# A change to a kernel

A Trainium2 kernel in raw Bass. Each change is traced through the code before it is run; then its result is given, and at the end why.

## The inputs

From the reference program:

~~~python
kernel_name = 'mk_gps_d1_gnn_r8_a1f707'
~~~

The reference program's inputs, by name, type and shape:

~~~text
x: float32 [1250, 512]
src: int32 [40000]
dst: int32 [40000]
edge_attr_20: float32 [40000, 20]
edge_attr_3: float32 [40000, 3]
edge_weight: float32 [40000]
L0_gnn_W_in2f_s: float32 [128, 128]
L0_gnn_W_in2f_v: float32 [128, 128]
L0_gnn_Wf1: float32 [20, 128]
L0_gnn_bf1: float32 [128]
L0_gnn_Wf2: float32 [128, 768]
L0_gnn_bf2: float32 [768]
L0_gnn_W1_s: float32 [256, 128]
L0_gnn_W1_v: float32 [256, 128]
L0_gnn_W2_s: float32 [128, 128]
L0_gnn_W2_v: float32 [128, 128]
L0_mix_Wq: float32 [512, 512]
L0_mix_bq: float32 [512]
L0_mix_Wk: float32 [512, 512]
L0_mix_bk: float32 [512]
L0_mix_Wv: float32 [512, 512]
L0_mix_bv: float32 [512]
L0_mix_Wo: float32 [512, 512]
L0_mix_bo: float32 [512]
L0_mix_gamma: float32 [512]
L0_mix_beta: float32 [512]
L0_ffn_router_w: float32 [8, 512]
L0_ffn_w_gate: float32 [8, 512, 1024]
L0_ffn_w_up: float32 [8, 512, 1024]
L0_ffn_w_down: float32 [8, 1024, 512]
~~~

## The kernel

This version passes the check below. Parts that the changes do not touch are left out, as marked.

~~~python
from contextlib import ExitStack
import concourse.bass as bass
from concourse import mybir
import numpy as np
F32 = mybir.dt.float32
BF16 = mybir.dt.bfloat16
I32 = mybir.dt.int32
U32 = mybir.dt.uint32
ALU = mybir.AluOpType
ACT = mybir.ActivationFunctionType
AX = mybir.AxisListType
P = 128
N, D = 1250, 512
NC_, CR = 10, 125
DJ = D // P
# ... lines 16 to 25 left out
GC = FG * QC
NF = -(-NQ // FG)
W = 32
NG = -(-N // P)
TS = P // W
NB = NG * TS
# ... lines 32 to 35 left out
NS = 4 * TS
# ... lines 37 to 39 left out
SCOLS = -(-SMAX // P)
# ... lines 41 to 43 left out
R = 20
# ... lines 45 to 48 left out
GR = 16
GT = P // GR
ZG = -(-(NB + 1) * GT // P)
# ... lines 52 to 54 left out
EX, HID = 8, 1024
# ... lines 56 to 63 left out
COLS = [(0, 500), (500, 500), (1000, 250)]
BIG = 3.0e38
C_ID, C_TRI, C_IOTA = 0, P, 2 * P
C_REV = C_IOTA + NB
C_ONE = C_REV + EX
C_TILE = C_ONE + P
NKEEP = C_TILE + SCOLS
# ... lines 71 to 78 left out
def constants():
# ... lines 80 to 90 left out
    for d in range(ZI):
# ... lines 92 to 95 left out
        own = p % GT if d < ZG else p % GR
# ... lines 97 to 103 left out
class Chain:
    def __init__(self, eng, sem):
        self.eng, self.sem, self.n = eng, sem, 0
    def __call__(self, ins):
        self.n += 1
        ins.then_inc(self.sem, 1)
        self.eng.wait_ge(self.sem, self.n)
def gps_layer(nc, t, out):
    ctx = ExitStack()
    with ctx:
        def sb(name, shape, dt=F32):
            return ctx.enter_context(nc.sbuf_tensor(name, shape, dt))
        def sem(name):
            return ctx.enter_context(nc.semaphore(name))
# ... lines 118 to 122 left out
        psum = ctx.enter_context(nc.psum_tensor("psum", [P, 8 * 512], F32))
        bank = [psum[:, i * 512:(i + 1) * 512] for i in range(8)]
        const = sb("const", [P, NKEEP])
        ident = const[:, C_ID:C_ID + P]
        xrow = sb("xrow", [P, NC_, D])
        stats = sb("stats", [P, NC_, 6])
        mv = sb("mv", [P, NC_, 2])
        rstd = sb("rstd", [P, NC_])
        small = sb("small", [P, 4])
        st_group = sb("st_group", [1, SCOLS * P], I32)
# ... lines 133 to 138 stand in the diff
        bias = sb("bias", [P, D])
        wf2 = sb("wf2", [P, D])
        w_in = sb("w_in", [P, 2, P])
        w1 = sb("w1", [P, 4, P])
        w2 = sb("w2", [P, 2, P])
        routw = sb("routw", [P, DJ, EX])
        passed = sem("passed")
        def wait_alone(eng, s, value):
            eng.wait_ge(s, value)
            eng.sem_inc(passed, 1)
# ... lines 149 to 154 left out
        with ExitStack() as inner:
            def sbi(name, shape, dt=F32):
                return inner.enter_context(nc.sbuf_tensor(name, shape, dt))
# ... lines 158 to 169 left out
            place = sbi("place", [P, EK], I32)
            tri_b, sel_b, col_b = sbi("tri_b", [P, P], BF16), sbi("sel_b", [P, NB], BF16), sbi("col_b", [P, P + NB - 1], BF16)
            cnt_i, nt, off, end = sbi("edges_i", [P, 1], I32), sbi("nt", [P, 1]), sbi("off", [P, 1]), sbi("end", [P, 1])
            diag = sbi("diag", [P // 2, 3, NB])
            picked = sbi("picked", [P, ZI, NB])
# ... lines 175 to 180 stand in the diff
            spread = sbi("spread", [P, TS, NG])
            tb = sbi("tb", [P, TS + 1, SCOLS])
# ... lines 183 to 185 left out
            rsq, rn, rc = sbi("rsq", [P, GC, 3]), sbi("rn", [P, 2, GC]), sbi("rc", [P, GC])
# ... lines 187 to 201 left out
            qT = spare[:, 0:DJ * N].rearrange("p (m n) -> p m n", m=DJ)
            ke = spare[:, DJ * N:DJ * N + 2 * D].rearrange("p (a d) -> p a d", a=2)
            kt_ = sbi("kt_", [P, 2, D])
            kvb = sbi("kvb", [P, DJ, P + 2])
            zeros = xT[:].rearrange("p m n -> p (m n)")[:, 0:GR * RECW]
            qe, tab, y, ao = ke, ke, ks, kt_
            aoT = vs[:].rearrange("p a g d -> p (a g d)")[:, 0:2 * DJ * CR].rearrange("p (a j n) -> p a j n", a=2, j=DJ)
            member_s, cast_s, col_mm, counted, tile_mm, based, diag_s, row_mm = (sem(n_) for n_ in (
                "member_done", "constants_cast", "counts_mm", "tiles_counted", "tile_starts_mm", "bases_done", "diagonals", "rows_mm"))
# ... lines 211 to 225 stand in the diff
            k_mm, v_mm, k_biased, v_rows, k_exp, ks_rows, kv_mm, kvb_s = (sem(n_) for n_ in (
# ... lines 227 to 234 stand in the diff
            PB, TQ = (bank[0], bank[1], bank[2], bank[4]), bank[3]
            TAB = (bank[0], bank[1], bank[2], bank[4], bank[5])
            RING = len(PB)
            POS_AT = {u: range((u - 1) * 4, u * 4) for u in range(1, 11)}
# ... lines 239 to 250 stand in the diff
            PROJ_END = max(PROJ_AT) + 1
            KEYS_IN, ZEROS_OUT, QUERIES_IN = 6, 8, 16
            assert PROJ_END <= NQ
            with nc.Block() as block:
                @block.sync
                def _(sp):
# ... lines 257 to 260 left out
                    sp.dma_start(to_i[:, 0:EF], main("src")).then_inc(load_s, 16)
                    sp.wait_ge(cleared, 1)
                    sp.dma_start(to_i[:ELAST, EF:EK], last("src")).then_inc(load_s, 16)
                    sp.dma_start(sconst[:], t["consts"][:, NKEEP:]).then_inc(load_c, 16)
                    sp.dma_start(const[:], t["consts"][:, 0:NKEEP]).then_inc(load_c, 16)
# ... lines 266 to 349 left out
                def _(pe):
                    def quad(u):
# ... lines 352 to 356 left out
                        if u >= 2:
                            pe.wait_ge(x_read, u - 1)
                        nc.tensor.matmul(HP[u % 2][:, 0:k_ * P // W], fT[:k_, g % 2, u % FG, :], wf1[:k_, 0:k_ * P // W], start=True, stop=True).then_inc(quad_mm, 1)
                    def turn_edges(g):
                        pe.wait_ge(one_done, g + 1)
                        if g >= 1:
                            pe.wait_ge(f_done, g)
# ... lines 364 to 366 left out
                        ins.then_inc(raw_turned, 1)
                    def position(n_, b, c0, c1):
                        if n_ >= RING:
                            pe.wait_ge(pos_read, n_ - RING + 1)
                        nc.tensor.matmul(PB[n_ % RING][:, 0:c1 - c0], tri_b[:], member[:, b, c0:c1], start=True, stop=False)
                        nc.tensor.matmul(PB[n_ % RING][:, 0:c1 - c0], sel_b[:, b:b + 1].to_broadcast([P, P]), base[:, c0:c1],
                                         start=False, stop=True).then_inc(pos_mm, 1)
                    def turn_x(c):
# ... lines 375 to 381 stand in the diff
                            src = xn[:CR, c, 0:P] if j == 0 else xn[:CR, c, P + j - 1:D:3]
                            ins = nc.tensor.transpose(bank[c % 2][:, j * CR:(j + 1) * CR], src, const[:CR, C_ID:C_ID + CR])
                        ins.then_inc(pe_s, 1)
                    def table_rows(c):
                        pe.wait_ge(turned_copied, c + 1)
                        if c == 0:
                            pe.wait_ge(load_w, 16 * 2)
                        if c >= 1:
                            pe.wait_ge(table_copied, c)
# ... lines 391 to 393 left out
                        ins.then_inc(table_mm, 1)
# ... lines 395 to 400 stand in the diff
                            ins = nc.tensor.matmul(bank[c % 2][:CR, :], xT[:, j, c * CR:(c + 1) * CR], wk[:, j, :],
                                                   start=(j == 0), stop=(j == DJ - 1))
                        ins.then_inc(k_mm, 1)
                    def values(c):
                        if c == 0:
                            pe.wait_ge(table_copied, NC_)
# ... lines 407 to 412 left out
                    def kv_sums(c):
                        pe.wait_ge(v_rows, c + 1)
                        pe.wait_ge(ks_rows, c + 1)
                        for g in range(DJ):
                            ins = nc.tensor.matmul(bank[4 + g // 2][:, (g % 2) * 256:(g % 2) * 256 + P + 1], ks[:CR, c % 2, g * P:(g + 1) * P],
                                                   vs[:CR, c % 2, g, 0:P + 1], start=(c == 0 and g % 2 == 0), stop=(c == NC_ - 1),
                                                   skip_group_check=True)
                        ins.then_inc(kv_mm, 1)
                    def queries(i):
                        m, n0, nn = QS[i]
# ... lines 423 to 466 left out
                    nc.tensor.matmul(bank[MM][:, 320:321], sconst[:, C_TRI2 - NKEEP:C_TRI2 - NKEEP + P], nt[:], start=True, stop=True).then_inc(tile_mm, 1)
                    pe.wait_ge(diag_s, 1)
                    nc.tensor.matmul(bank[MM][:, 328:328 + 3 * NB], const[:P // 2, C_ONE:C_ONE + P], diag[:].rearrange("p a b -> p (a b)"),
                                     start=True, stop=True).then_inc(row_mm, 1)
# ... lines 471 to 475 left out
                    for u in range(NQ):
                        if u:
                            quad(u)
                        if u % FG == 2 and u // FG + 1 < NF:
# ... lines 480 to 488 stand in the diff
                            ins.then_inc(tabs_mm, 1)
                        if u in TURN_AT:
                            turn_x(TURN_AT[u])
                        if u - 1 in TURN_AT:
                            table_rows(TURN_AT[u - 1])
                        if u in K_AT:
                            keys(K_AT[u])
                        if u in V_AT:
# ... lines 497 to 507 left out
                        if u - 1 in PROJ_AT:
# ... lines 509 to 518 stand in the diff
                        if g >= 2:
                            act.wait_ge(quad_mm, (g - 1) * FG)
                        n_ = min(FG, NQ - g * FG)
                        if g == NF - 1:
                            nc.scalar.copy(fT[:W, g % 2, n_ - 1, :], TQ[:W, (n_ - 1) * P:n_ * P])
                            n_ -= 1
                        nc.scalar.copy(fT[:, g % 2, 0:n_, :], TQ[:, 0:n_ * P].rearrange("p (i e) -> p i e", e=P)).then_inc(f_done, 1)
                    def softplus(u):
                        n_ = P * min(QC, EK - u * QC)
                        x, l = HP[u % 2][:, 0:n_], soft[:, u % 2, 0:n_]
                        act.wait_ge(quad_mm, u + 1)
                        if u >= 2:
# ... lines 531 to 540 stand in the diff
                        if c == 0:
                            act.wait_ge(zeroed, 16 * ZI)
                            act.wait_ge(zeros_out, 16 * (NBLK - MINBLK))
                        nc.scalar.copy(xT[:, :, c * CR:(c + 1) * CR],
                                       bank[c % 2][:, 0:DJ * CR].rearrange("p (j n) -> p j n", j=DJ)).then_inc(turned_copied, 1)
                    def copy_table(c):
# ... lines 547 to 549 left out
                        nc.scalar.mul(tab[:CR, c % 2, :], bank[2][:CR, :], float(P) ** -0.5).then_inc(table_copied, 1)
                    def key_exp(c):
                        act.wait_ge(k_biased, c + 1)
                        if c < 2:
# ... lines 554 to 561 stand in the diff
                        act.wait_ge(q_biased, i + 1)
                        if i < 2:
                            act.wait_ge(ks_rows, NC_)
# ... lines 565 to 572 stand in the diff
                        if c >= 2:
                            act.wait_ge(p_mm, c - 1)
                        if c == 0:
                            act.wait_ge(kv_mm, NC_)
                        nc.scalar.copy(aoT[:, c % 2, :, :], bank[2][:, 0:DJ * CR].rearrange("p (j n) -> p j n", j=DJ)).then_inc(o_turned, 1)
# ... lines 578 to 585 stand in the diff
                    nc.scalar.copy(col_b[:], sconst[:, C_COL - NKEEP:C_COL - NKEEP + P + NB - 1])
                    nc.scalar.copy(tri_b[:], const[:, C_TRI:C_TRI + P])
                    nc.scalar.copy(sel_b[:], sconst[:, C_SEL - NKEEP:C_SEL - NKEEP + NB]).then_inc(cast_s, 1)
                    lengths(0)
                    copy_edges(0)
                    for u in range(NQ + 1):
# ... lines 592 to 594 left out
                            lengths(u // FG + 1)
                        if u % FG == 2 and u // FG + 1 < NF:
# ... lines 597 to 604 stand in the diff
                        if u - 1 in TURN_AT:
                            copy_table(TURN_AT[u - 1])
                        if u in K_AT:
                            key_exp(K_AT[u])
# ... lines 609 to 615 left out
                def _(dve):
                    link = Chain(dve, chain)
                    def weights_a(g):
# ... lines 619 to 621 left out
                        nc.vector.memset(r[:, 0:n_, RONE], 1.0).then_inc(one_done, 1)
# ... lines 623 to 636 left out
                    def equal(u):
                        iota = const[:, C_IOTA:C_IOTA + W].unsqueeze(1)
# ... lines 639 to 643 left out
                    def record(u):
# ... lines 645 to 649 left out
                        dve.wait_ge(eq_done, u + 1)
                        if u % FG == 0:
                            dve.wait_ge(cc_done, u // FG + 1)
                        nc.vector.tensor_tensor(r[:, :, RO:RDST].rearrange("p j (v w) -> p j v w", v=4),
                                                eq[:, u % 2, 0:n_].unsqueeze(2).to_broadcast([P, n_, 4, W]),
                                                cc[:, u // FG % 2, u % FG * QC:u % FG * QC + n_, :].unsqueeze(3).to_broadcast([P, n_, 4, W]), ALU.mult).then_inc(hot_done, 1)
                        dve.wait_ge(quad_ln, u + 1)
                        nc.vector.scalar_tensor_tensor(r[:, :, 0:P], HP[u % 2][:, 0:n_ * P].rearrange("p (j f) -> p j f", j=n_), 0.0,
                                                       soft[:, u % 2, 0:n_ * P].rearrange("p (j f) -> p j f", j=n_),
                                                       ALU.max, ALU.add).then_inc(x_read, 1)
                    def position(n_, b, c0, c1):
                        dve.wait_ge(pos_mm, n_ + 1)
                        if n_ >= 2:
# ... lines 663 to 673 stand in the diff
                        link(nc.vector.tensor_scalar(passes[:], cnt_i[0:1, 0:1], (NS // TS).bit_length() - 1, None, ALU.arith_shift_right))
                        link(nc.vector.tensor_tensor(tile1[:], ng, first[:].unsqueeze(2).to_broadcast([P, NG, TS]), ALU.add))
                        link(nc.vector.tensor_scalar(tile0[:].rearrange("p g j -> p (g j)"), nrow[:, 1, :], 1.0 / P, None, ALU.mult))
                        link(nc.vector.tensor_tensor(tile0[:], tile0[:], first[:].unsqueeze(2).to_broadcast([P, NG, TS]), ALU.subtract))
                        for j in range(SCOLS):
                            s = const[:, C_TILE + j:C_TILE + j + 1].to_broadcast([P, NG])
# ... lines 680 to 719 left out
                    def query_bias(i):
                        m, n0, nn = QS[i]
                        dve.wait_ge(q_mm, i + 1)
                        nc.vector.tensor_scalar(qT[:, m, n0:n0 + nn], bank[i % 2][:, 0:nn], bq[:, m:m + 1], None, ALU.add).then_inc(q_biased, 1)
                    def query_rows(i):
                        m, n0, nn = QS[i]
# ... lines 726 to 814 left out
                    for u in range(NQ + 1):
# ... lines 816 to 825 left out
                        if u - 1 in POS_AT and u not in POS_AT:
                            dve.wait_ge(pos_read, 2 * NB)
# ... lines 828 to 834 left out
                        if u == ROOT_AT:
# ... lines 836 to 838 left out
                            nc.vector.tensor_scalar(rstd[:CR, :], mv[:CR, :, 1], EPS, None, ALU.add).then_inc(var_ready, 1)
                            link(nc.vector.memset(kvb[:], 0.0))
                            link(nc.vector.memset(vs[:], 1.0))
                        if u in NORM_AT:
                            dve.wait_ge(root_done, 1)
# ... lines 844 to 849 stand in the diff
                            dve.wait_ge(tabs_mm, 1)
                            for j in range(TS):
                                nc.vector.tensor_copy(st_tile[:, j, :], TAB[j][0:1, 0:SCOLS * P])
                            nc.vector.tensor_scalar(st_group[:], TAB[TS][0:1, 0:SCOLS * P], float(NG - 1), None, ALU.min).then_inc(tabs_done, 1)
                        if u in K_AT:
                            keys(K_AT[u])
                            constants_in(K_AT[u])
                        if u in V_AT:
# ... lines 858 to 873 left out
        shared = w_ctx.enter_context(nc.sbuf_tensor("shared", [P, max(3 * DJ * HID, NG * 8 * P)], F32))
# ... lines 875 to 880 left out
        with ExitStack() as agg_ctx:
            agg = shared[:, 0:NG * 8 * P].rearrange("p (g c) -> p g c", g=NG)
            with ExitStack() as edge_ctx:
                def sbe(name, shape, dt=F32):
# ... lines 885 to 899 stand in the diff
                    return eng.value_load(passes[0:1, 0:1], min_val=MINIT, max_val=MAXIT)
                with nc.Block() as block:
                    @block.sync
                    def _(sp):
                        n = n_passes(sp)
                        def load(u, st):
                            for j in range(TS):
                                tile = sp.value_load(st_tile[0:1, j, bass.ds(st, 1)], min_val=0, max_val=NT - 1)
                                sp.dma_start(er[:, u, j, :], edge_list[bass.ds(tile * P, P), :]).then_inc(rec_in[u], 16)
                        for u in range(NU - 1):
                            load(u, u)
                        with sp.Fori(0, n) as it:
                            for u in range(NU):
                                wait_alone(sp, summed, it * NU + (u + 2))
                                load((u + NU - 1) % NU, it * NU + (u + NU - 1))
                        for u in range(NU):
                            wait_alone(sp, rec_in[u], n * (16 * TS) + (16 * TS if u < NU - 1 else 0))
                    @block.gpsimd
                    def _(pool):
# ... lines 919 to 927 left out
                        with pool.Fori(0, n) as it:
                            for k in range(NS):
                                k7 = k + G - 1
                                if k7 % TS == 0:
                                    wait_alone(pool, rec_in[(k7 // TS) % NU], it * (16 * TS) + 16 * TS * (1 + k7 // NS))
                                wait_alone(pool, made, it * (2 * NS) + (2 * k + 1))
                                gather(k7 % NS)
                        for k in range(G):
                            wait_alone(pool, gathered[k], n * (16 * NS // G) + (16 if k < G - 1 else 0))
                    @block.scalar
                    def _(act):
                        n = n_passes(act)
                        def copy_hidden(u, st):
                            act.wait_ge(turned_h, st + 1)
                            act.wait_ge(w_mm, st * TS + TS)
                            nc.scalar.copy(hT[:, u % 2, :], TP[u % 2][:]).then_inc(h_done, 1)
                        def seed(k, q):
# ... lines 945 to 962 stand in the diff
                        def messages(k, q, st, landed):
                            m, w, g = msg[:, k % (2 * TS)], WP[k % TS], gat[:, k % G, :]
                            dve.wait_ge(w_mm, q + (2 * TS + 1))
                            dve.wait_ge(gathered[k % G], landed)
                            dve.wait_ge(summed, st + 1)
                            nc.vector.tensor_tensor(m[:, 0:8:7, :], g[:, 0:P].unsqueeze(1).to_broadcast([P, 2, P]),
                                                    w[:, 0:2 * P].rearrange("p (a f) -> p a f", a=2), ALU.mult).then_inc(made, 1)
                            nc.vector.tensor_tensor(m[:, 1:7, :].rearrange("p (a i) f -> p a i f", a=2),
# ... lines 971 to 991 stand in the diff
                        def turn_hidden(u, st, landed):
                            pe.wait_ge(rec_in[u], landed)
# ... lines 994 to 1003 stand in the diff
                            pe.wait_ge(made, st * (2 * TS) + 2 * TS)
# ... lines 1005 to 1040 stand in the diff
                        sp.dma_start(w[0][:], view[:, 0:nj, :]).then_inc(w_in_s[0], 16)
# ... lines 1042 to 1066 stand in the diff
                sT = sbn("sT", [P, N])
                vT = sbn("vT", [P, 3, N])
# ... lines 1069 to 1092 left out
                with nc.Block() as block:
# ... lines 1094 to 1106 left out
                    def _(pe):
                        def layer(k):
                            n0, nn = COLS[k]
# ... lines 1110 to 1160 left out
                    def _(act):
                        nc.scalar.preload_act_table_set("natural_log_exp_and_others")
                        def layer(k):
                            n0, nn = COLS[k]
# ... lines 1165 to 1202 left out
                    def _(dve):
                        link = Chain(dve, nchain)
                        nc.vector.memset(zero_i[:], 0).then_inc(zero_done, 1)
                        def soft(k):
                            n0, nn = COLS[k]
# ... lines 1208 to 1292 left out
        with ExitStack() as inner:
            def sbi(name, shape, dt=F32):
                return inner.enter_context(nc.sbuf_tensor(name, shape, dt))
# ... lines 1296 to 1301 left out
            ids_in, z_in, turned, zt_done, gu_mm, silu_done, hid_slots, y_mm, y_bank, y_out = (sem(n_) for n_ in (
# ... lines 1303 to 1458 left out
~~~

## The check

Each version is built for the chip and then run in the instruction-level simulator with its race detector on. The run must end, and the outputs must be finite and agree with the reference within bounds. A version can fail by a data race, a semaphore race, a deadlock, NaN or inf, wrong values, a read of memory that it has not written, or a refusal by the build. The simulator fills memory that was never written with NaN and refuses most reads of bytes that still belong to an earlier tile.

## Change 1, to the kernel above

~~~diff
--- before.py
+++ after.py
@@ -133,6 +133,7 @@
         scratch = sb("scratch", [P, TS * SCOLS * P])
         st_tile = scratch[0:1, :].bitcast(I32).rearrange("p (j s) -> p j s", j=TS)
         passes = sb("passes", [1, 1], I32)
+        perm = sb("perm", [1, NB], I32)
         gates = sb("gates", [P, NC_, 2])
         slots = sb("slots", [P, NC_, 2], I32)
         starts = sb("starts", [1, EX + 1], I32)
@@ -175,6 +176,9 @@
             tail, tail_r, tail_ok = sbi("tail", [P, ZI]), sbi("tail_r", [P, ZI]), sbi("tail_ok", [P, ZI])
             tail_i, rest_i, zero_at = sbi("tail_i", [P, ZI], I32), sbi("rest_i", [P, ZI], I32), sbi("zero_at", [P, ZI], I32)
             nrow = sbi("nrow", [P, 3, NB])
+            key_row, key, rank = sbi("key_row", [P // 2, NB]), sbi("key", [P // 2, 1]), sbi("rank", [P // 2, 1])
+            beats, order = sbi("beats", [P // 2, NB]), sbi("order", [P // 2, NB])
+            sorted_ = sbi("sorted", [P // 2, 3, NB])
             ns, ends, first = sbi("ns", [P, NG]), sbi("ends", [P, NG]), sbi("first", [P, NG])
             past, inside = sbi("past", [P, SCOLS, NG]), sbi("inside", [P, SCOLS, NG])
             tile0, tile1 = sbi("tile0", [P, NG, TS]), sbi("tile1", [P, NG, TS])
@@ -211,15 +215,16 @@
             pos_mm, pos_read, placed_cols, zero_idx, zeros_made, zeroed = (sem(n_) for n_ in (
                 "positions_mm", "positions_read", "places_done", "zero_rows_found", "tail_zeros", "tail_zeros_out"))
             raw_in = [sem("edges_in0"), sem("edges_in1")]
-            cleared, wf1_clear, one_done, raw_turned, f_done, sq_done, len_ln, inv_len, cc_done= (sem(n_) for n_ in (
+            cleared, wf1_clear, one_done, raw_turned, f_done, sq_done, inv_len, cc_done= (sem(n_) for n_ in (
                 "inputs_cleared", "radial_weights_cleared", "ones_column", "edges_turned", "edges_copied",
-                "squares_done", "length_log", "inverse_length", "factors_done"))
+                "squares_done", "inverse_length", "factors_done"))
             tabs_s, tabs_mm, tabs_done = sem("tables_found"), sem("tables_mm"), sem("tables_done")
-            quad_mm, quad_abs, quad_exp, eq_done, quad_ln, x_read, hot_done = (sem(n_) for n_ in (
-                "radial_mm", "radial_abs", "radial_exp", "equal_done", "radial_ln", "records_made", "onehots_done"))
+            ranked, sort_mm = sem("buckets_ranked"), sem("sorted_mm")
+            quad_mm, eq_done, quad_ln, x_read, hot_done = (sem(n_) for n_ in (
+                "radial_mm", "equal_done", "radial_ln", "records_made", "onehots_done"))
             placed = [sem(f"records_placed{i}") for i in range(3)]
             chain, added_in = sem("front_chain"), sem("residual_constants")
-            var_ready, root_ln, root_done, mean_s, pe_s = (sem(n_) for n_ in ("var_ready", "norm_log", "norm_root", "norm_done", "turned"))
+            var_ready, root_done, mean_s, pe_s = (sem(n_) for n_ in ("var_ready", "norm_root", "norm_done", "turned"))
             turned_copied, table_mm, table_copied, table_out = (
                 sem("turned_copied"), sem("table_mm"), sem("table_copied"), [sem("table_out0"), sem("table_out1")])
             load_m, load_q, zeros_out = sem("load_m"), sem("load_q"), sem("zero_rows_out")
@@ -227,8 +232,7 @@
                 "k_mm", "v_mm", "k_biased", "v_rows", "k_exp", "ks_rows", "kv_mm", "kv_diag"))
             q_mm, q_biased, q_exp, q_rows = (sem(n_) for n_ in ("q_mm", "q_biased", "q_exp", "q_done"))
             o_mm, o_norm, o_turn, o_turned, p_mm, y_done = (sem(n_) for n_ in ("o_mm", "o_norm", "o_turn", "o_turned", "p_mm", "y_done"))
-            mvar, mlog, mroot = sem("mix_var"), sem("mix_log"), sem("mix_root")
-            achain = sem("mix_chain_a")
+            mvar, mroot, achain = sem("mix_var"), sem("mix_root"), sem("front_chain_a")
             QS = [(m, n0, nn) for m in range(DJ) for n0, nn in COLS]
             HP = bank[6:8]
             CC, MM = 64, 5
@@ -239,12 +243,13 @@
             STAT_AT = {2: (0, 1), 3: (2, 3), 4: (4, 5), 5: (6, 7), 6: (8, 9)}
             ROOT_AT = 7
             NORM_AT = {8: (0, 1), 9: (2, 3), 10: (4, 5), 11: (6, 7), 12: (8, 9)}
-            TABS_AT = 11
-            TURN_AT = {12 + c: c for c in range(NC_)}
-            TURN_END = 12 + NC_
-            K_AT = {TURN_END + 1 + 2 * c: c for c in range(NC_)}
-            V_AT = {TURN_END + 2 + 2 * c: c for c in range(NC_)}
-            KV_END = TURN_END + 2 * NC_ + 1
+            SORT_AT = 17
+            TURN_AT = {11 + c: c for c in range(NC_)}
+            TURN_END = 11 + NC_
+            TABS_AT = TURN_END + 2
+            K_AT = {TURN_END + 3 + 2 * c: c for c in range(NC_)}
+            V_AT = {TURN_END + 4 + 2 * c: c for c in range(NC_)}
+            KV_END = TURN_END + 2 * NC_ + 3
             Q_AT = {KV_END + 1 + i: i for i in range(len(QS))}
             HEAD_AT = {KV_END + 1 + len(QS) + 2 * c: c for c in range(NC_)}
             PROJ_AT = {u + 1: c for u, c in HEAD_AT.items()}
@@ -375,7 +380,6 @@
                         pe.wait_ge(mean_s, c + 1)
                         if c == 0:
                             pe.wait_ge(pos_read, 2 * NB)
-                            pe.wait_ge(tabs_done, 1)
                         if c >= 2:
                             pe.wait_ge(turned_copied, c - 1)
                         for j in range(DJ):
@@ -395,6 +399,7 @@
                     def keys(c):
                         if c == 0:
                             pe.wait_ge(load_m, 16 * 7)
+                            pe.wait_ge(tabs_done, 1)
                         if c >= 2:
                             pe.wait_ge(k_biased, c - 1)
                         for j in range(DJ):
@@ -480,9 +485,14 @@
                             turn_edges(u // FG + 1)
                         for b in POS_AT.get(u, ()):
                             position(NB + b, b, CC, EK)
+                        if u == SORT_AT + 1:
+                            pe.wait_ge(ranked, 1)
+                            nc.tensor.matmul(bank[MM][:, 0:3 * NB], const[:P // 2, C_ONE:C_ONE + P], sorted_[:].rearrange("p a b -> p (a b)"),
+                                             start=True, stop=True).then_inc(sort_mm, 1)
                         if u == TABS_AT:
                             pe.wait_ge(tabs_s, 1)
-                            pe.wait_ge(pos_read, 2 * NB)
+                            pe.wait_ge(turned_copied, NC_)
+                            pe.wait_ge(table_copied, NC_)
                             for k in range(TS + 1):
                                 for j in range(SCOLS):
                                     ins = nc.tensor.matmul(TAB[k][0:1, j * P:(j + 1) * P], tb[:, k, j:j + 1], ident, start=True, stop=True)
@@ -509,10 +519,10 @@
                             project(PROJ_AT[u - 1])
                 @block.scalar
                 def _(act):
+                    alink = Chain(act, achain)
                     def lengths(g):
                         act.wait_ge(sq_done, g + 1)
-                        nc.scalar.activation(rn[:, g % 2, :], rn[:, g % 2, :], ACT.Ln).then_inc(len_ln, 1)
-                        act.wait_ge(len_ln, g + 1)
+                        alink(nc.scalar.activation(rn[:, g % 2, :], rn[:, g % 2, :], ACT.Ln))
                         nc.scalar.activation(rn[:, g % 2, :], rn[:, g % 2, :], ACT.Exp, scale=-0.5).then_inc(inv_len, 1)
                     def copy_edges(g):
                         act.wait_ge(raw_turned, g + 1)
@@ -531,10 +541,8 @@
                             act.wait_ge(x_read, u - 1)
                         if u == 0:
                             act.wait_ge(wf1_clear, 1)
-                        nc.scalar.activation(l, x, ACT.Abs).then_inc(quad_abs, 1)
-                        act.wait_ge(quad_abs, u + 1)
-                        nc.scalar.activation(l, l, ACT.Exp, scale=-1.0).then_inc(quad_exp, 1)
-                        act.wait_ge(quad_exp, u + 1)
+                        alink(nc.scalar.activation(l, x, ACT.Abs))
+                        alink(nc.scalar.activation(l, l, ACT.Exp, scale=-1.0))
                         nc.scalar.activation(l, l, ACT.Ln, scale=0.5, bias=half[:, 0:1]).then_inc(quad_ln, 1)
                     def copy_x(c):
                         act.wait_ge(pe_s, c + 1)
@@ -554,8 +562,7 @@
                             act.wait_ge(table_out[c], 16 * (NC_ // 2))
                         else:
                             act.wait_ge(ks_rows, c - 1)
-                        nc.scalar.activation(ke[:CR, c % 2, :], kt_[:CR, c % 2, :], ACT.Relu, scale=-1.0).then_inc(achain, 1)
-                        act.wait_ge(achain, c + 1)
+                        alink(nc.scalar.activation(ke[:CR, c % 2, :], kt_[:CR, c % 2, :], ACT.Relu, scale=-1.0))
                         nc.scalar.activation(ke[:CR, c % 2, :], ke[:CR, c % 2, :], ACT.Exp, scale=-1.0).then_inc(k_exp, 1)
                     def query_exp(i):
                         m, n0, nn = QS[i]
@@ -565,8 +572,7 @@
                         else:
                             act.wait_ge(q_rows, i - 1)
                         e = qe[:, i % 2, 0:nn]
-                        nc.scalar.activation(e, qT[:, m, n0:n0 + nn], ACT.Relu, scale=-1.0).then_inc(achain, 1)
-                        act.wait_ge(achain, NC_ + i + 1)
+                        alink(nc.scalar.activation(e, qT[:, m, n0:n0 + nn], ACT.Relu, scale=-1.0))
                         nc.scalar.activation(e, e, ACT.Exp, scale=-1.0).then_inc(q_exp, 1)
                     def copy_o(c):
                         act.wait_ge(o_turn, c + 1)
@@ -578,8 +584,7 @@
                     def root(c):
                         r = rstd[:CR, c:c + 1]
                         act.wait_ge(mvar, c + 1)
-                        nc.scalar.activation(r, r, ACT.Ln).then_inc(mlog, 1)
-                        act.wait_ge(mlog, c + 1)
+                        alink(nc.scalar.activation(r, r, ACT.Ln))
                         nc.scalar.activation(r, r, ACT.Exp, scale=-0.5).then_inc(mroot, 1)
                     nc.scalar.preload_act_table_set("natural_log_exp_and_others")
                     act.wait_ge(load_c, 16 * 2)
@@ -597,8 +602,7 @@
                             copy_edges(u // FG + 1)
                         if u == ROOT_AT:
                             act.wait_ge(var_ready, 1)
-                            nc.scalar.activation(rstd[:CR, :], rstd[:CR, :], ACT.Ln).then_inc(root_ln, 1)
-                            act.wait_ge(root_ln, 1)
+                            alink(nc.scalar.activation(rstd[:CR, :], rstd[:CR, :], ACT.Ln))
                             nc.scalar.activation(rstd[:CR, :], rstd[:CR, :], ACT.Exp, scale=-0.5).then_inc(root_done, 1)
                         if u in TURN_AT:
                             copy_x(TURN_AT[u])
@@ -663,11 +667,25 @@
                             dve.wait_ge(pos_read, n_ - 1)
                         nc.vector.copy_predicated(place_f[:, n_ % 2, c0:c1], member[:, b, c0:c1].bitcast(mybir.dt.uint16),
                                                   PB[n_ % RING][:, 0:c1 - c0]).then_inc(pos_read, 1)
+                    def ranks():
+                        h_ = P // 2
+                        iota = const[:h_, C_IOTA:C_IOTA + NB]
+                        own = const[:h_, C_TILE:C_TILE + 1]
+                        nc.vector.scalar_tensor_tensor(key_row[:], bank[MM][:h_, 328:328 + NB], float(P // 2), iota, ALU.mult, ALU.subtract)
+                        link(nc.vector.scalar_tensor_tensor(key[:], nt[:h_], float(P // 2), own, ALU.mult, ALU.subtract))
+                        link(nc.vector.tensor_scalar(beats[:], key_row[:], key[:, 0:1], None, ALU.is_gt))
+                        link(nc.vector.tensor_reduce(rank[:], beats[:], AX.X, ALU.add))
+                        link(nc.vector.tensor_scalar(order[:], iota, rank[:, 0:1], None, ALU.is_equal))
+                        for k, v in enumerate((nt[:h_], off[:h_], own)):
+                            ins = nc.vector.tensor_scalar(sorted_[:, k, :], order[:], v[:, 0:1], None, ALU.mult)
+                        ins.then_inc(ranked, 1)
                     def tables():
-                        dve.wait_ge(row_mm, 1)
-                        link(nc.vector.tensor_copy(nrow[:].rearrange("p a b -> p (a b)"), bank[MM][:, 328:328 + 3 * NB]))
+                        dve.wait_ge(sort_mm, 1)
+                        link(nc.vector.tensor_copy(nrow[:].rearrange("p a b -> p (a b)"), bank[MM][:, 0:3 * NB]))
+                        nc.vector.tensor_copy(perm[:], nrow[0:1, 2, :])
                         ng = nrow[:, 0, :].rearrange("p (g j) -> p g j", j=TS)
                         link(nc.vector.tensor_reduce(ns[:], ng, AX.X, ALU.max))
+                        link(nc.vector.tensor_scalar(ns[:], ns[:], 1.0, None, ALU.max))
                         link(nc.vector.tensor_tensor_scan(ends[:], ns[:], ns[:], 0.0, ALU.add, ALU.max))
                         link(nc.vector.tensor_tensor(first[:], ends[:], ns[:], ALU.subtract))
                         link(nc.vector.tensor_scalar(cnt_i[0:1, 0:1], ends[0:1, NG - 1:NG], float(NS // TS - 1), None, ALU.add))
@@ -844,6 +862,8 @@
                             for c in NORM_AT[u]:
                                 nc.vector.tensor_scalar(xn[:CR, c, :], xrow[:CR, c, :], mv[:CR, c, 0:1], rstd[:CR, c:c + 1],
                                                         ALU.subtract, ALU.mult).then_inc(mean_s, 1)
+                        if u == SORT_AT:
+                            ranks()
                         if u == TABS_AT - 1:
                             tables()
                         if u == TABS_AT:
@@ -885,15 +905,15 @@
                     return edge_ctx.enter_context(nc.sbuf_tensor(name, shape, dt))
                 NU = NS // TS
                 G = 8
-                LEAD, TURN_J, SUM_J, ADD_J = 3, 0, 3, 3
+                LEAD = 3
                 er = sbe("er", [P, NU, TS, RECW])
                 hT = sbe("hT", [P, 2, TS * P])
                 gat = sbe("gat", [P, G, D])
                 msg = sbe("msg", [P, 2 * TS, 8, P])
                 rec_in = [sem(f"records_loaded{u}") for u in range(NU)]
                 gathered = [sem(f"gathered{j}") for j in range(G)]
-                turned_h, h_done, w_mm, made, summed, sums_read, opened, seeded = (sem(n_) for n_ in (
-                    "hidden_turned", "hidden_copied", "filters_mm", "messages_made", "summed", "sums_read", "banks_opened", "bias_seeded"))
+                turned_h, h_done, w_mm, made, summed, sums_read, opened, seeded, msg_clear = (sem(n_) for n_ in (
+                    "hidden_turned", "hidden_copied", "filters_mm", "messages_made", "summed", "sums_read", "banks_opened", "bias_seeded", "messages_cleared"))
                 WP, TP = bank[0:4], bank[4:6]
                 SUMS = psum[:, 6 * 512:8 * 512]
                 def n_passes(eng):
@@ -945,18 +965,25 @@
                             if not (isinstance(q, int) and q < TS):
                                 act.wait_ge(made, q * 2 - 2 * (TS - 1))
                             nc.scalar.copy(WP[k % TS][:], bias[:]).then_inc(seeded, 1)
+                        def store_sums(st):
+                            b = act.value_load(st_group[0:1, bass.ds(st, 1)], min_val=0, max_val=NG - 1)
+                            act.wait_ge(summed, st + 3)
+                            act.wait_ge(sums_read, st + 1)
+                            nc.scalar.copy(agg[:, bass.ds(b, 1), :].rearrange("p b c -> p (b c)"), SUMS).then_inc(sums_read, 1)
+                        act.sem_inc(sums_read, 1)
                         act.wait_ge(opened, 1)
-                        for k in range(TS):
-                            seed(k, k)
                         for st in range(2):
                             copy_hidden(st, st)
+                        for k in range(TS + LEAD):
+                            seed(k, k)
                         with act.Fori(0, n) as it:
                             for u in range(NU):
                                 for j in range(TS):
-                                    k = u * TS + j
+                                    k = u * TS + j + LEAD
                                     seed(k, it * NS + (k + TS))
-                                    if j == 0:
+                                    if j == 1:
                                         copy_hidden(u, it * NU + (u + 2))
+                                store_sums(it * NU + u)
                     @block.vector
                     def _(dve):
                         n = n_passes(dve)
@@ -971,21 +998,14 @@
                                                     g[:, P:D].rearrange("p (i f) -> p i f", i=3).unsqueeze(1).to_broadcast([P, 2, 3, P]),
                                                     w[:, 2 * P:4 * P].rearrange("p (a f) -> p a f", a=2).unsqueeze(2).to_broadcast([P, 2, 3, P]),
                                                     ALU.mult).then_inc(made, 1)
-                        def add_sums(st):
-                            b = dve.value_load(st_group[0:1, bass.ds(st, 1)], min_val=0, max_val=NG - 1)
-                            dve.wait_ge(summed, st + 3)
-                            dve.wait_ge(sums_read, st + 1)
-                            a = agg[:, bass.ds(b, 1), :].rearrange("p b c -> p (b c)")
-                            nc.vector.tensor_tensor(a, a, SUMS, ALU.add).then_inc(sums_read, 1)
-                        nc.vector.memset(agg[:], 0.0).then_inc(sums_read, 1)
+                        nc.vector.memset(msg[:, 0, 0:4, :], 0.0).then_inc(msg_clear, 1)
+                        dve.wait_ge(opened, 1)
                         for k in range(LEAD):
                             messages(k, k, 0, 16)
                         with dve.Fori(0, n) as it:
                             for k in range(NS):
                                 kl = k + LEAD
                                 messages(kl % NS, it * NS + kl, it * NU + kl // TS, it * (16 * NS // G) + 16 * (1 + kl // G))
-                                if k % TS == ADD_J:
-                                    add_sums(it * NU + k // TS)
                     @block.tensor
                     def _(pe):
                         n = n_passes(pe)
@@ -994,10 +1014,7 @@
                             for j in range(TS):
                                 ins = nc.tensor.transpose(TP[u % 2][:, j * P:(j + 1) * P], er[:, u, j, 0:P], ident)
                             ins.then_inc(turned_h, 1)
-                        def filters(k, q, st):
-                            if k % TS == 0:
-                                pe.wait_ge(h_done, st + 1)
-                            pe.wait_ge(seeded, q + 1)
+                        def filters(k):
                             nc.tensor.matmul(WP[k % TS][:], hT[:, (k // TS) % 2, (k % TS) * P:(k % TS + 1) * P], wf2[:],
                                              start=False, stop=True, skip_group_check=True).then_inc(w_mm, 1)
                         def sums(u, st):
@@ -1005,36 +1022,51 @@
                             pe.wait_ge(sums_read, st + 1)
                             for j in range(TS):
                                 nc.tensor.matmul(SUMS[j * W:(j + 1) * W, 0:4 * P], er[:, u, j, RO:RO + W],
-                                                 msg[:, (u % 2) * TS + j, 0:4, :].rearrange("p c f -> p (c f)"), start=True, stop=True)
+                                                 msg[:, (u % 2) * TS + j, 0:4, :].rearrange("p c f -> p (c f)"),
+                                                 start=False, stop=True, skip_group_check=True)
                             for v in range(1, 4):
                                 for j in range(TS):
                                     ins = nc.tensor.matmul(SUMS[j * W:(j + 1) * W, 4 * P:8 * P].rearrange("w (c f) -> w c f", f=P)[:, 0:v + 1:v, :],
                                                            er[:, u, j, RO + v * W:RO + (v + 1) * W],
                                                            msg[:, (u % 2) * TS + j, 3 + v:8:4 - v, :],
-                                                           start=(v == 1), stop=(v == 3), skip_group_check=True)
+                                                           start=False, stop=(v == 3), skip_group_check=True)
                             ins.then_inc(summed, 1)
                         pe.sem_inc(w_mm, 2 * TS)
                         pe.sem_inc(summed, 2)
                         for st in range(2):
                             turn_hidden(st, st, 16 * TS)
                         for k in range(TS):
-                            ins = nc.tensor.matmul(WP[k][:], ident, wf2[:], start=True, stop=True)
+                            nc.tensor.matmul(WP[k][:], ident, wf2[:], start=True, stop=True)
+                        pe.wait_ge(msg_clear, 1)
+                        for k in range(2):
+                            ins = nc.tensor.matmul(SUMS[:, k * 4 * P:(k + 1) * 4 * P], ident, msg[:, 0, 0:4, :].rearrange("p c f -> p (c f)"),
+                                                   start=True, stop=True)
                         ins.then_inc(opened, 1)
+                        pe.wait_ge(h_done, 1)
+                        pe.wait_ge(seeded, LEAD)
                         for k in range(LEAD):
-                            filters(k, k, 0)
+                            filters(k)
                         with pe.Fori(0, n) as it:
                             for u in range(NU):
                                 st = it * NU + u
-                                for j in range(TS):
-                                    kl = u * TS + j + LEAD
-                                    filters(kl % NS, it * NS + kl, it * NU + kl // TS)
-                                    if j == TURN_J:
-                                        turn_hidden((u + 2) % NU, st + 2, it * (16 * TS) + 16 * TS * (1 + (u + 2) // NU))
-                                    if j == SUM_J:
-                                        sums(u, st)
+                                pe.wait_ge(seeded, st * TS + TS)
+                                filters(u * TS + LEAD)
+                                pe.wait_ge(h_done, st + 2)
+                                pe.wait_ge(seeded, st * TS + (TS + LEAD))
+                                for k in range(LEAD):
+                                    filters((u + 1) * TS + k)
+                                turn_hidden((u + 2) % NU, st + 2, it * (16 * TS) + 16 * TS * (1 + (u + 2) // NU))
+                                sums(u, st)
             aggT = agg_ctx.enter_context(nc.sbuf_tensor("aggT", [P, 8, NG * P], F32))
-            agg_turned, agg_copied, w_scaled = sem("sums_turned"), sem("sums_copied"), sem("node_weights")
+            agg_turned, placed_a, placed_b, w_scaled, parted = (sem(n_) for n_ in (
+                "sums_turned", "sums_placed_a", "sums_placed_b", "node_weights", "groups_parted"))
             with nc.Block() as block:
+                def place_sums(eng, copy, i, g, quarters, done):
+                    src = psum[:, (i % 4) * 1024:(i % 4 + 1) * 1024].rearrange("p (c j w) -> p c w j", c=8, j=TS)
+                    for j in quarters:
+                        b = eng.value_load(perm[0:1, g * TS + j:g * TS + j + 1], min_val=0, max_val=NB - 1)
+                        ins = copy(aggT[:].rearrange("p c (w b) -> p c w b", b=NB)[:, :, :, bass.ds(b, 1)], src[:, :, :, j:j + 1])
+                    ins.then_inc(done, 1)
                 @block.sync
                 def _(sp):
                     for w, view, nj in w_views:
@@ -1042,25 +1074,31 @@
                 @block.vector
                 def _(dve):
                     a, b = float(2 * P) ** -0.5, float(P) ** -0.5
+                    for g in reversed(range(1, NG)):
+                        nc.vector.tensor_tensor(agg[:, g, :], agg[:, g, :], agg[:, g - 1, :], ALU.subtract).then_inc(parted, 1)
                     nc.vector.tensor_scalar(w1[:, 0, :], w1[:, 0, :], Y0 * a, None, ALU.mult)
                     nc.vector.tensor_scalar(w1[:, 1, :], w1[:, 1, :], a / float(np.sqrt(3.0)), None, ALU.mult)
                     nc.vector.tensor_scalar(w1[:, 2, :], w1[:, 2, :], a, None, ALU.mult)
                     nc.vector.tensor_scalar(w1[:, 3, :], w1[:, 3, :], Y0 * a, None, ALU.mult)
                     nc.vector.tensor_scalar(w2[:], w2[:], b, None, ALU.mult).then_inc(w_scaled, 1)
+                    for i, g in enumerate(reversed(range(NG))):
+                        dve.wait_ge(agg_turned, i + 1)
+                        place_sums(dve, nc.vector.tensor_copy, i, g, (2, 3), placed_b)
                 @block.tensor
                 def _(pe):
-                    for b in range(NG):
-                        if b >= 4:
-                            pe.wait_ge(agg_copied, b - 3)
+                    for i, g in enumerate(reversed(range(NG))):
+                        pe.wait_ge(parted, min(i + 1, NG - 1))
+                        if i >= 4:
+                            pe.wait_ge(placed_a, i - 3)
+                            pe.wait_ge(placed_b, i - 3)
                         for c in range(8):
-                            ins = nc.tensor.transpose(psum[:, (b % 4) * 1024 + c * P:(b % 4) * 1024 + (c + 1) * P], agg[:, b, c * P:(c + 1) * P], ident)
+                            ins = nc.tensor.transpose(psum[:, (i % 4) * 1024 + c * P:(i % 4) * 1024 + (c + 1) * P], agg[:, g, c * P:(c + 1) * P], ident)
                         ins.then_inc(agg_turned, 1)
                 @block.scalar
                 def _(act):
-                    for b in range(NG):
-                        act.wait_ge(agg_turned, b + 1)
-                        sums_ = psum[:, (b % 4) * 1024:(b % 4 + 1) * 1024].rearrange("p (c j w) -> p c w j", c=8, j=TS)
-                        nc.scalar.copy(aggT[:].rearrange("p c (w b) -> p c w b", b=NB)[:, :, :, b * TS:(b + 1) * TS], sums_).then_inc(agg_copied, 1)
+                    for i, g in enumerate(reversed(range(NG))):
+                        act.wait_ge(agg_turned, i + 1)
+                        place_sums(act, nc.scalar.copy, i, g, (0, 1), placed_a)
             with ExitStack() as node_ctx:
                 def sbn(name, shape, dt=F32):
                     return node_ctx.enter_context(nc.sbuf_tensor(name, shape, dt))
~~~

### Trace

1. Hunks in order.
- `perm` [1,NB] i32 is added. So are `key_row`, `key`, `rank`, `beats`, `order` and `sorted_`, under 1.2 KB per partition in all.
- Five semaphores of the front go and `ranked` and `sort_mm` come. `achain` is kept for a new `alink`.
- The schedule changes: `SORT_AT` 17, `TURN_AT` 11..20, `TABS_AT` 23, `K_AT` from 24.
- The `tabs_done` wait moves from `turn_x` to `keys`. PE gains a sort matmul into `bank[MM]` columns 0:120, and TABS waits on turned/table copies.
- `ranks()` is new. `tables()` reads the sorted rows, writes `perm`, and clamps `ns` to at least 1.
- Edge block: `SUMS` is opened once and accumulates throughout. ACT stores running sums to `agg`, and PE's filters are regrouped.
- Aggregate block: DVE subtracts neighbouring groups, then ACT and DVE both place columns by `perm`.

2. Sizes. `C_TILE` follows `C_ONE + P`, NB=40, NG=10, TS=4, W=32. len(QS)=12, so new KV_END = 21+23 = 44, the last HEAD is 45+12+18 = 75, PROJ is 76 and PROJ_END is 77 (76 before). `assert PROJ_END <= NQ` needs NQ of at least 77; the line setting NQ is left out. One more than before is a small demand. The SBUF total cannot be formed. Semaphores go -5, +2, +1 and +2, so the number does not grow.

3. Does `alink` replace every removed wait? Each Abs, Ln, Relu or first Exp whose wait was removed is followed by `self.eng.wait_ge(self.sem, self.n)` in the same ACT order. The old `achain` values c+1 and NC_+i+1 counted exactly the key and query uses, and both are converted. This one closes.

4. Does `ranks()` lack a wait for `row_mm`? The old wait stood in `tables()` and is gone. DVE reaches u=17 only after `dve.wait_ge(pos_mm, n_ + 1)` for positions of u=1..10. PE issues those after `.then_inc(row_mm, 1)`, and the Trainium skill says matmuls complete in program order. So columns 328:448 of bank 5 are written. Until u=18 no printed line rewrites bank 5: turns use banks 0 and 1, table rows bank 2, edge turns bank 3.

5. Values in `ranks()`. key = 64·nt − p, and `own` is the stage index column 0, used as s in `tables`. The keys are distinct, so `beats` counts the larger ones and `rank` is a descending position. Rows 40..63, if nt is 0 there, give −p, below every bucket's key, so rank 40 matches no iota and they add zero. `key_row` is unlinked, but the link on `key` waits for a later instruction of the FIFO Vector queue. `sorted_` is read by PE after `ranked`, which is on the last of the three writes. Only one operand of `key_row`'s instruction is in PSUM, so it is legal.

6. PE at u=18 waits `ranked`, from DVE u=17. DVE there needs at most records up to that iteration, whose quads PE has issued. Then `sort_mm`, `tables()` at DVE u=22, `tabs_s`, and PE at u=23. TAB banks 0, 1, 2, 4 and 5: turn reads end with `turned_copied` NC_, bank 2 with `table_copied` NC_, positions with the wait in `turn_x(0)`, and bank 5 is copied before `tabs_s`. `keys(0)` at u=24 waits `tabs_done` before bank 0 is rewritten. `values(0)` follows at 25.

7. Turn at 11 instead of 12: `pos_read` 2·NB needs DVE's positions of u=10, fed by PE u=10, and `mean_s` 1 comes at DVE u=8. ACT's `zeroed` and `zeros_out` waits come one trip earlier. The lines that produce those, and any other use of `nrow` row 2, are left out.

8. Edge semaphores, start. `w_mm`=8, `summed`=2, `sums_read`=1 from `act.sem_inc(sums_read, 1)`. DVE clears msg slot 0. PE waits `msg_clear`, opens both SUMS banks with zeros, and increments `opened`; DVE waits for it before `messages(0)` overwrites the zeros. ACT copies hidden 0 and 1 (w_mm needs 4 and 8), then seeds 0..3 freely. Seeds 4, 5 and 6 wait made 2, 4, 6. PE filters 0..2 need only h_done 1 and seeded 3, so messages 0..2 run and seeds 4..6 follow.

9. Trip st. PE waits seeded 4st+4, runs filter 4st+3, waits h_done st+2 and seeded 4st+7, runs filters 4st+4..6, turns st+2, sums st. ACT seeds 4st+7..4st+10, which wait on messages 4st+3..4st+6. Those messages need filters that PE issues before `sums(st)`, and summed at most st+2, which `sums(st-1)` gives. `copy_hidden(st+2)` waits w_mm 4st+12, which filter 4st+3 meets, and turned_h st+3, issued before `sums(st)`. `store_sums(st)` waits summed st+3. PE's next sums wait sums_read st+2, which that store gives. At st=0, a middle trip and the last, no wait depends on itself. The last trip's extra turn uses stage n·NU+1; n·NU+3 stages are loaded.

10. Accumulation. The skill says a matmul without `first_mm` adds where the bit is set. The opening writes all 128 partitions and all columns of both banks, so every later write adds. Columns 1..3 of the second bank are written once per tile set, as before. ACT's stored value for group b is the running sum. `ns` of at least 1 gives every group a stage, so all ten slots of `agg` are written without the removed memset. Trailing stages clamp to group 9 and overwrite with a later running sum; tiles outside a bucket depend on the left-out masks.

11. Subtraction runs g=9..1, each reading `agg[g-1]` before it is altered. PE waits parted 1..9, then 9 for g=0, the slot left as stored. Running sums lose a little fp32 accuracy, but the magnitudes stay of the order of one pass over the edges. `perm` holds rank to bucket, and the old column was `b * TS + j` with j the quadrant, so the new column `perm[g*TS+j]` is consistent. PE reuses a bank pair only after both `placed_a` and `placed_b` i-3. ACT and DVE write distinct columns, since `perm` is a permutation.

12. ACT and DVE both wait `agg_turned` i+1 and then read the same two banks, columns j=0,1 against 2,3, with nothing between them. Is that a conflict? The skill states that ScalarE-read with VectorE-read on one bank and quadrant raises `PSUM_COLLISION` on silicon, disjoint columns included. No line orders them. As memory accesses they are two reads, of disjoint bytes, so no value depends on their order; whether the simulator's detector counts a read-read bank overlap cannot be read from the kernel. This suspicion stays open.

13. Weighing. The semaphore chains, banks, slot reuse, sorting and placement all close. The one open access is the pair in step 12, a hardware hazard that touches no shared written byte. Lesser doubts are the left-out tail-zero lines and NQ. The riskiest new edge access, PE adding into SUMS while ACT stores, is closed by `pe.wait_ge(sums_read, st + 1)`. The forecast leans to a pass, with a bank conflict as the main alternative.

Verdict before the run: it passes the check (chance of passing: 62 in 100).

### Result

The version failed with a data race.

~~~text
PsumBankConflict: PSUM bank conflict (core 0): DVE READ(psum) and the earlier Activation READ(psum) both use PSUM bank 0, partitions 0-31, and nothing orders them: the earlier instruction is Activation instruction #911 and engine DVE is only synchronized with Activation instructions through #910.
Prior Instruction I-7091 : ACT TensorCopy out=[dt.float32@aggT_set:R[Activation_tmp_7094][[10240, 128], [40, 256]]] in=[dt.float32@psum_set:[[4096, 128], [128, 8], [1, 32]]] 
Current Instruction I-6695 : DVE TensorCopy out=[dt.float32@aggT_set:R[DVE_tmp_6698][[10240, 128], [40, 256]]] in=[dt.float32@psum_set+64:[[4096, 128], [128, 8], [1, 32]]] 
~~~

## Trying a fix

Step 12 found this: `place_sums` sends Activation instruction #911 and DVE, synchronized only through #910, to bank 0; offset 64 is DVE's quarter 2. Each bank holds four `c` chunks, so dividing the copies by `c` instead of quarter gives each engine its own bank.

~~~diff
--- before.py
+++ after.py
@@ -1062,9 +1062,9 @@
                 "sums_turned", "sums_placed_a", "sums_placed_b", "node_weights", "groups_parted"))
             with nc.Block() as block:
-                def place_sums(eng, copy, i, g, quarters, done):
+                def place_sums(eng, copy, i, g, c0, done):
                     src = psum[:, (i % 4) * 1024:(i % 4 + 1) * 1024].rearrange("p (c j w) -> p c w j", c=8, j=TS)
-                    for j in quarters:
+                    for j in range(TS):
                         b = eng.value_load(perm[0:1, g * TS + j:g * TS + j + 1], min_val=0, max_val=NB - 1)
-                        ins = copy(aggT[:].rearrange("p c (w b) -> p c w b", b=NB)[:, :, :, bass.ds(b, 1)], src[:, :, :, j:j + 1])
+                        ins = copy(aggT[:].rearrange("p c (w b) -> p c w b", b=NB)[:, c0:c0 + 4, :, bass.ds(b, 1)], src[:, c0:c0 + 4, :, j:j + 1])
                     ins.then_inc(done, 1)
                 @block.sync
@@ -1084,5 +1084,5 @@
                     for i, g in enumerate(reversed(range(NG))):
                         dve.wait_ge(agg_turned, i + 1)
-                        place_sums(dve, nc.vector.tensor_copy, i, g, (2, 3), placed_b)
+                        place_sums(dve, nc.vector.tensor_copy, i, g, 4, placed_b)
                 @block.tensor
                 def _(pe):
@@ -1099,5 +1099,5 @@
                     for i, g in enumerate(reversed(range(NG))):
                         act.wait_ge(agg_turned, i + 1)
-                        place_sums(act, nc.scalar.copy, i, g, (0, 1), placed_a)
+                        place_sums(act, nc.scalar.copy, i, g, 0, placed_a)
             with ExitStack() as node_ctx:
                 def sbn(name, shape, dt=F32):
~~~

ACT now reads only even banks and DVE only odd ones; their `aggT` chunks are disjoint, and both completion waits still guard bank reuse. Every chunk and quarter is copied once. Each engine makes 40 register loads instead of 20, so register pressure is the main new risk. A later value error could also have been hidden, but the placement arithmetic is unchanged, so a pass is likely. Chance of passing: 83 in 100.

The patched version passed the check.

The run confirms that dividing the copies by `c` removes the bank conflict, and that no other fault lay behind it in this check; the patched version was not run on a chip. The patch cures the fault without a new wait: both engines may still copy one group at the same time, each from its own bank. It gives up only that each engine now issues 40 smaller copies and 40 register loads there instead of 20.

## Why change 1 failed

The deciding rule is on the Trainium skill's PSUM page: two different engines on one bank and quadrant at once raise `PSUM_COLLISION`, reads against reads and disjoint columns included. Before the change only ACT read these banks in that block. On a chip the failing version would be harmed when the copies overlap: the page measured error 1004 and mostly wrong data for colliding reads.

The trace in hindsight. Step 12 found the pair and quoted the rule, yet set against it that "they are two reads, of disjoint bytes, so no value depends on their order". That is true of their order, but the hazard is their overlap in time: by the page just cited colliding readers mostly get wrong data, and disjoint columns do not help. Step 13 then called it a hazard "that touches no shared written byte" and leaned to a pass. That is true but no ground for a pass, since the check counts this bank conflict as a data race. The column arithmetic of `src` and two waits on the same `agg_turned` value showed the hazard before the run; that the detector reports two reads was shown only by the run.

Step 13's "all close" does not hold for banks, and its next sentence already excepts the pair of step 12.

To carry over. When two different engines access PSUM, compute every bank and quadrant that each access touches; if they share a bank and quadrant and nothing orders the two accesses, forecast a conflict, even where both only read disjoint columns.
